# A change to a kernel

A Trainium2 kernel in raw Bass. Each change is traced through the code before it is run; then its result is given, and at the end why.

## The inputs

From the reference program:

~~~python
kernel_name = 'mk_macaron_d1_jaxref_r8_d94de5'
~~~

The reference program's inputs, by name, type and shape:

~~~text
L0_attn_x: float32 [4, 512, 128]
L0_attn_W_attn: float32 [384, 128]
L0_attn_b_attn: float32 [384]
L0_attn_W_proj: float32 [128, 128]
L0_attn_b_proj: float32 [128]
L0_ffn_wqkv: float32 [2, 128, 1536]
L0_ffn_q_scale: float32 [2, 64]
L0_ffn_k_scale: float32 [2, 64]
L0_ffn_wo: float32 [2, 512, 128]
L0_ffn_ln_g: float32 [2, 128]
L0_ffn_ln_b: float32 [2, 128]
L0_ffn_w1: float32 [2, 128, 682]
L0_ffn_b1: float32 [2, 682]
L0_ffn_w2: float32 [2, 341, 128]
L0_ffn_b2: float32 [2, 128]
~~~

## The kernel

This version passes the check below. Parts that the changes do not touch are left out, as marked.

~~~python
import math
import concourse.bass as bass
from concourse import mybir
from contextlib import ExitStack
import numpy as np
BATCH, SEQ, DIM = 4, 512, 128
HEADS, DH, WIN = 8, 64, 64
INNER = HEADS * DH
LAYERS = 2
HID = int(DIM * 4 * 2 / 3)
TILES = SEQ // 128
HB = [114, 114, HID - 228]
HO = [0, 114, 228]
NH, HD = 16, DIM // 16
BIG = -1e30
ARENA = 27216
C_ID, C_CEN, C_ONE, C_F = 0, 128, 256, 384
C_KEPT = C_F + 2 * SEQ
C_MF, C_MS, C_CS, C_CT = (C_KEPT + 128 * i for i in range(4))
C_COS = C_KEPT + 512
C_SIN = C_COS + 2 * SEQ // 2
C_ALL = C_SIN + 2 * SEQ // 2
V_B1, V_B2, V_G, V_B, V_Q, V_V, V_P, V_O = 0, 12, 14, 16, 18, 20, 21, 22
def b1_column(l, a, m):
    return V_B1 + 4 * m + 2 * l + a
def constants():
    c = np.zeros((128, C_ALL), np.float32)
# ... lines 28 to 60 left out
    c[:, C_F + SEQ:C_KEPT] = f
    return c
def macaron(nc, x, W_attn, b_attn, W_proj, b_proj, wqkv, q_scale, k_scale, wo, ln_g, ln_b,
            w1, b1, w2, b2, cst, out):
    F, BF = mybir.dt.float32, mybir.dt.bfloat16
    FR = mybir.dt.float32r
    ALU, ACT, AX = mybir.AluOpType, mybir.ActivationFunctionType, mybir.AxisListType.X
    ctx = ExitStack()
    with ctx:
        def sb(name, shape, dt=F):
            return ctx.enter_context(nc.sbuf_tensor(name, shape, dt))
        def sem(name):
            return ctx.enter_context(nc.semaphore(name))
        PS = ctx.enter_context(nc.psum_tensor("PS", [128, 8, 512], F))
# ... lines 75 to 79 left out
        C = sb("C", [128, C_KEPT])
# ... lines 81 to 105 left out
        def carve(*shape):
            n = int(np.prod(shape))
            v = arena[:, at[0]:at[0] + n]
            at[0] += n
            if len(shape) == 2:
                v = v.rearrange("p (a b) -> p a b", a=shape[0])
            if len(shape) == 3:
                v = v.rearrange("p (a b c) -> p a b c", a=shape[0], b=shape[1])
            if len(shape) == 4:
                v = v.rearrange("p (a b c d) -> p a b c d", a=shape[0], b=shape[1], c=shape[2])
            return v
        sq = carve(1024)
        nrm = carve(3, 16)
# ... lines 119 to 124 left out
        kT = carve(2, 4, 128)
        v_s = carve(4, INNER)
        vm = carve(2, INNER)
        p_s = carve(2, HEADS, 128)
        nmax = carve(2, HEADS)
# ... lines 130 to 136 left out
        V_SLOT = TILES * NH * (HD + 1) + 32
# ... lines 138 to 150 left out
        def stack(k, i):
            n = NH * SEQ // 2
            return (stacks_0, stacks_1)[k][:, i * n:(i + 1) * n]
        def v_slot(k):
            return (stacks_0, stacks_1)[k][:, NH * SEQ:]
        def v_heads(k):
            return v_slot(k)[:, 0:TILES * NH * (HD + 1)].rearrange("p (t h d) -> p t h d", t=TILES, h=NH)
        qstb, kstb = ([stack(k, i).bitcast(BF).rearrange("p (h t) -> p h t", h=NH) for k in range(2)]
                      for i in range(2))
# ... lines 160 to 167 left out
        CS = arena[:, beyond + 1024:beyond + 1024 + C_ALL - C_KEPT]
        scr = nc.dram_tensor("scr", (3, 2, 128, SEQ), BF, kind="Internal").ap()
        scrm = nc.dram_tensor("scrm", (3, NH, TILES, 128), BF, kind="Internal").ap()
# ... lines 171 to 185 left out
        bias_ps = sem("bias_ps")
        eps_set = sem("eps_set")
        zeroed = sem("zeroed")
        hi_done = sem("hi_done")
        h_ready = sem("h_ready")
        w_hi = sem("w_hi")
        w_split = sem("w_split")
        w_again = sem("w_again")
        qk_done = sem("qk_done")
        qkv_done = sem("qkv_done")
        sq_done = sem("sq_done")
        v_ready = sem("v_ready")
        ss_done = sem("ss_done")
        ssc_done = sem("ssc_done")
        lnq_done = sem("lnq_done")
        r_done = sem("r_done")
        qn_done = sem("qn_done")
        rots_done = sem("rots_done")
        rotc_done = sem("rotc_done")
        qr_done = sem("qr_done")
        kr_done = sem("kr_done")
        qktr_done = sem("qktr_done")
        qzhi_done = sem("qzhi_done")
        qzlo_done = sem("qzlo_done")
        kt_done = sem("kt_done")
        sclo_done = sem("sclo_done")
        sc_done = sem("sc_done")
        maxlo_done = sem("maxlo_done")
        max_done = sem("max_done")
        exp_done = sem("exp_done")
        rden_done = sem("rden_done")
        pn_done = sem("pn_done")
        pttr_done = sem("pttr_done")
        pta_done = sem("pta_done")
        ptd_done = sem("ptd_done")
        pv_done = sem("pv_done")
        oev_done = sem("oev_done")
        wo_done = sem("wo_done")
        z_done = sem("z_done")
        vm_done = sem("vm_done")
        cen_done = sem("cen_done")
        hc_done = sem("hc_done")
        csq_done = sem("csq_done")
        var_done = sem("var_done")
        lnr_done = sem("lnr_done")
        rstd_done = sem("rstd_done")
        hn_done = sem("hn_done")
        g_done = sem("g_done")
        gl_done = sem("gl_done")
        a_done = sem("a_done")
        u_done = sem("u_done")
        w2_done = sem("w2_done")
        y_ready = sem("y_ready")
        x_ready = sem("x_ready")
        out_ps = sem("out_ps")
        out_sb = sem("out_sb")
        stored = sem("stored")
        stack_rows = sem("stack_rows")
        m_qk = sem("m_qk")
        m_v = sem("m_v")
        m_vp = sem("m_vp")
        m_f = sem("m_f")
        m_p1 = sem("m_p1")
        m_r1 = sem("m_r1")
        m_p2 = sem("m_p2")
        m_p3 = sem("m_p3")
        m_sav = sem("m_sav")
        m_stk = sem("m_stk")
        m_s = sem("m_s")
        m_max = sem("m_max")
        m_t = sem("m_t")
        m_m1 = sem("m_m1")
        m_m2 = sem("m_m2")
        m_m3 = sem("m_m3")
        m_m4 = sem("m_m4")
        m_msav = sem("m_msav")
        m_st = sem("m_st")
        m_exp = sem("m_exp")
        m_pv = sem("m_pv")
        m_osb = sem("m_osb")
        m_ot = sem("m_ot")
        m_rec = sem("m_rec")
        m_yt = sem("m_yt")
        m_ytt = sem("m_ytt")
        m_ya = sem("m_ya")
        m_pr = sem("m_pr")
        m_hc = sem("m_hc")
        max_stacked = [sem(f"max_stacked{g}") for g in range(4)]
        def y_count(L, b):
            return (L + L // 2) * 4 + b + 1
        def y_after(L, b):
            return (L + 1 + L // 2) * 4 + b + 1
        def tile(L, b, j, back):
            while j < back:
                if isinstance(b, int) and b == 0:
                    if L % 2 == 0:
                        return None
                    L, b = L - 1, BATCH
                b, back = b - 1, back - 4
            return L, b, j - back
        def stages(L, b, j, live):
            return [(L, b, j) if live else None] + [tile(L, b, j, k) if live or j < k else None
                                                   for k in range(1, 5)]
        def late(t, n):
            return not isinstance(t[1], int) or num(t) >= n
        def num(t):
            L, b, j = t
            return 16 * L + 4 * b + j
        def norm_index(L, b):
            if L == 1 and isinstance(b, int) and b == BATCH - 1:
                return 12
            return (4 + 4 * L + b) if L < 2 else (SECOND_NORM + 4 + 4 * (L - 2) + b)
        def mid_norm(n):
            return 12 + n if n else 11
        SECOND_NORM = 16
        CENTRE_BANK, VARIANCE_BANK = (3, 4, 5, 6), (0, 1, 2, 7)
        PAIRS, LAG = 8 * BATCH, 4
        def slots(r):
            work = [None, None, None]
            if r % 2 == 0:
                if 1 <= r // 2 <= 4 * BATCH:
                    work[0] = ("max", r // 2 - 1)
                if r >= LAG + 2:
                    work[1:] = [("pv", (r - LAG - 2) // 2), ("o", (r - LAG - 2) // 2)]
            else:
                b = r // 8
                if r == 1:
                    work = [("centre", 1), ("variance", 1), None]
                if r % 8 == (3 if b == 0 else 1) and b + 1 < BATCH:
                    work = [("q", b + 1), ("k", b + 1), None]
                if r % 8 == 5 and b >= 1:
                    work = [("y", b - 1), ("project", b - 1), None]
                if r % 8 == 7 and b + 1 < BATCH:
                    work = [("v", b + 1), None, None]
                    if b + 2 < BATCH:
                        work[1:] = [("centre", b + 2), ("variance", b + 2)]
            return work
        ROUNDS = PAIRS + LAG
        ROUND = [("scores", 0), ("transposed", 0), ("scores", 1), ("slot", 0), ("scores", 2),
                 ("transposed", 1), ("scores", 3), ("slot", 1), ("transposed", 2), ("scores", 4), ("slot", 2)]
        TAIL = [("pv", 4 * BATCH - 1), ("o", 4 * BATCH - 1), ("y", BATCH - 1), ("project", BATCH - 1)]
        USES = [w for r in range(ROUNDS) for w in slots(r) if w is not None] + TAIL
        def bank_of(what, n):
            early = {"centre": 0, "variance": 1, "q": 0, "k": 1, "v": 2}
            return PS[:, early[what] if n == 0 and what in early else 7, :]
        def freed(what, n):
            return {"centre": (m_hc, n + 1), "variance": (lnr_done, mid_norm(n) + 1),
                    "q": (m_f, 2 * n + 1), "k": (m_f, 2 * n + 2), "v": (m_vp, n + 1),
                    "max": (m_m2, n + 1), "pv": (m_osb, n + 1), "o": (m_yt, n + 1),
                    "y": (m_ya, n + 1), "project": (x_ready, 4 + n + 1)}[what]
        def s_units(n):
            h = 2 * (n % 8)
            return [[(0, h, 3)], [(0, h, 2), (384, h, 0)], [(0, h + 1, 3)],
                    [(0, h + 1, 2), (384, h + 1, 0)], [(0, h, 1), (256, h + 1, 1)]]
        def st_units(n):
            h = 2 * (n % 8)
            return [[(0, 0, h, 0), (1, 0, h, 1), (1, 384, h, 3)],
                    [(2, 0, h + 1, 0), (3, 0, h + 1, 1), (3, 384, h + 1, 3)],
                    [(4, 0, h, 2), (4, 256, h + 1, 2)]]
# ... lines 345 to 371 left out
            load_rows.append((rows[V_Q + c:V_Q + c + 1, :].rearrange("o (d h) -> o d h", d=HD),
                              b_attn[c * DIM:(c + 1) * DIM].rearrange("(o h d) -> o d h", o=1, h=NH)))
        load_rows.append((rows[V_V:V_V + 1, :], b_attn[2 * DIM:3 * DIM].rearrange("(o n) -> o n", o=1)))
        load_rows.append((rows[V_P:V_P + 1, :], b_proj.rearrange("(o n) -> o n", o=1)))
        @block.sync
        def _(sp):
            for dst, src, b in load_x[0::2]:
                sp.dma_start(dst, src).then_inc(x_loaded[b], 16)
            for dst, src in load_first:
                sp.dma_start(dst, src).then_inc(first_loaded, 16)
            for dst, src in load_w1:
                sp.dma_start(dst, src).then_inc(w1_loaded, 16)
            for dst, src in load_rest:
                sp.dma_start(dst, src).then_inc(rest_loaded, 16)
            def stack_max(n):
                b, g = n // 4, n % 4
                sp.wait_ge(m_m4, n + 1)
                sp.dma_start(scrm[:, 4 * g:4 * g + 4, :, :].rearrange("i h q t -> (h q) i t"),
                             mpartb[0:16, :, :]).then_inc(m_msav, 16)
                sp.wait_ge(m_msav, 16 * (n + 1))
                sp.dma_start(qstb[b % 2][72:75, 4 * g:4 * g + 4, :],
                             scrm[:, 4 * g:4 * g + 4, :, :].rearrange("i h q t -> i h (q t)")
                             ).then_inc(max_stacked[g], 16)
            def save_parts(b):
                sp.wait_ge(m_p3, b + 1)
                sp.dma_start(scr.rearrange("i c p t -> p i c t"), partb).then_inc(m_sav, 16)
            def stack_parts(b):
                k = b % 2
                sp.wait_ge(m_sav, 16 * (b + 1))
                sp.wait_ge(zeroed, 2 + min(b, 1))
                if b >= 2:
                    sp.wait_ge(m_st, 24 * (b - 1))
                q, kk = (scr[:, c].rearrange("i (d h) t -> i d (h t)", h=NH) for c in range(2))
                for i in range(3):
                    r = slice(24 * i, 24 * i + 24)
                    sp.dma_start(stack(k, 1)[r, :].bitcast(BF), kk).then_inc(m_stk, 16)
                    sp.dma_start(stack(k, 0)[r, :].bitcast(BF),
                                 q[i:i + 1].broadcast_to((3, HD, NH * SEQ))).then_inc(m_stk, 16)
                sp.dma_start(stack(k, 0)[72:75, :], stack(k, 0)[76:79, :]).then_inc(m_stk, 16)
            save_parts(0)
            stack_parts(0)
            for n in range(4 * BATCH):
                b = n // 4 + 1
                if b < BATCH and n in (2, 5, 9):
                    save_parts(b)
                if b < BATCH and n in (2, 6, 10):
                    stack_parts(b)
                stack_max(n)
            sp.wait_ge(m_pv, 4 * BATCH - 4)
            for l in range(LAYERS):
                sp.dma_start(wq_in[:, l, :], wqkv[l]).then_inc(w_again, 16)
            for b in range(BATCH):
                sp.wait_ge(out_sb, b + 1)
                sp.dma_start(out[b].rearrange("(n p) f -> p n f", p=128),
                             otok[:, b, :].rearrange("p (n f) -> p n f", f=DIM)
                             ).then_inc(stored, 16)
            sp.wait_ge(stored, 16 * BATCH)
        @block.tensor
        def _(pe):
            mm, tr = nc.tensor.matmul, nc.tensor.transpose
            def q_product(t):
                (L, b, j), n = t, num(t)
                pe.wait_ge(h_ready, n + 1)
                if isinstance(b, int) and n in (0, 16, 32):
                    pe.wait_ge(w_split, n // 16 + 1)
                if isinstance(b, int) and n == 0:
                    pe.wait_ge(vecs_done, 1)
                if not (isinstance(b, int) and n == 0):
                    pe.wait_ge(qn_done, n)
                    pe.wait_ge(v_ready, n)
                split_product(qk_ps[:, 0:512], L, j, 0)
            def split_product(out, L, j, c):
                hi, lo = (h_in[:, j % 2, i, :].bitcast(FR) for i in range(2))
                w_hi, w_lo = (w[:, L % 2, 512 * c:512 * c + 512].bitcast(FR) for w in (wqkv_s, wq_low))
                mm(out, hi, w_hi, start=True, stop=False)
                mm(out, hi, w_lo, start=False, stop=False)
                return mm(out, lo, w_hi, start=False, stop=True)
            def kv_products(t):
                L, b, j = t
                split_product(qk_ps[:, 512:1024], L, j, 1).then_inc(qk_done, 1)
                split_product(v_ps, L, j, 2).then_inc(qkv_done, 1)
            def qk_transposes(t):
                (L, b, j), n = t, num(t)
                pe.wait_ge(qr_done, n + 1)
                pe.wait_ge(kr_done, n + 1)
                if isinstance(b, int) and n in (0, 32):
                    pe.wait_ge(hn_done, L // 2 * SECOND_NORM + 4)
                if not (isinstance(b, int) and n < 2):
                    pe.wait_ge(pta_done, n - 1)
                    pe.wait_ge(ptd_done, n - 1)
                for i in range(8):
                    last = tr(tr_ps[:, i * 128:(i + 1) * 128], qr[:, i * 128:(i + 1) * 128], ident)
                last.then_inc(qktr_done, 1)
            def scores(t):
                (L, b, j), n = t, num(t)
                k = j % 2
                if not (isinstance(b, int) and n == 0):
                    pe.wait_ge(exp_done, n)
                m = (mask_inner if j else mask_start).rearrange("p (o n) -> p o n", o=1)
                for c in range(2):
                    mm(sc_ps[:, c * 512:(c + 1) * 512].rearrange("p (h n) -> p h n", h=4), identb,
                       m.broadcast_to((128, 4, 128)), start=True, stop=False)
                pe.wait_ge(qzhi_done, n + 1)
                pe.wait_ge(qzlo_done, n + 1)
                pe.wait_ge(kt_done, n + 1)
                for c in range(2):
                    for h in range(4 * c, 4 * c + 4):
                        o = sc_ps[:, h * 128:(h + 1) * 128]
                        keys = kT[:, k, h // 2, :]
                        base = keys.offset
                        step = (1 - 2 * k) * 512 + 64
                        split = bass.AP(keys.tensor, base, [list(keys.ap[0]), [step, 2], [1, 64]])
                        mm(o[0:64].rearrange("p (a c) -> p a c", a=2), qz[:, h, 0:64], split,
                           start=False, stop=h % 4 == 3)
                        last = mm(o[64:128], qz[:, h, 64:128], keys, start=False, stop=h % 4 == 3)
                    last.then_inc(sc_done if c else sclo_done, 1)
            def p_transposes(t, newer, behind):
                n = num(t)
                pe.wait_ge(pn_done, n + 1)
                if newer is not None:
                    m = num(newer)
                    pe.wait_ge(qzhi_done, m + 1)
                    pe.wait_ge(qzlo_done, m + 1)
                    pe.wait_ge(kt_done, m + 1)
                if t[2] == 1 and behind is not None:
                    pe.wait_ge(y_ready, y_after(behind[0], behind[1]))
                for h in range(HEADS):
                    last = tr(tr_ps[:, h * 128:(h + 1) * 128], p_s[:, t[2] % 2, h, :], ident)
                last.then_inc(pttr_done, 1)
            def pv(t):
                (L, b, j), n = t, num(t)
                pe.wait_ge(pta_done, n + 1)
                pe.wait_ge(ptd_done, n + 1)
                pe.wait_ge(v_ready, n + 1)
                pe.wait_ge(vm_done, n + 1)
                if not (isinstance(b, int) and n == 0):
                    pe.wait_ge(z_done, n)
                for w in range(2):
                    for h in range(HEADS):
                        r, c = 64 * (h % 2), (h // 2) * 128 + 64 * w
                        val = v_s[:, j, :] if w else vm[:, j % 2, :]
                        last = mm(o_ps[r:r + 64, c:c + 64], val[:, h * 64:(h + 1) * 64],
                                  pT[:, h, 64 * w:64 * w + 64], start=True, stop=True)
                last.then_inc(pv_done, 1)
            def project(t):
                L, n = t[0], num(t)
                pe.wait_ge(oev_done, n + 1)
                for k in range(4):
                    last = mm(o_ps[:, 0:128], wo_s[:, L % 2, k, :], oT[:, k, :], start=k == 0, stop=k == 3)
                last.then_inc(wo_done, 1)
            def mlp_centre(t):
                L, b, _ = t
                pe.wait_ge(z_done, num(t) + 1)
                mm(o_ps, centre, zT[:, b, 0:SEQ], start=True, stop=True).then_inc(cen_done, 1)
            def mlp_variance(t):
                q = norm_index(t[0], t[1])
                pe.wait_ge(csq_done, q + 1)
                mm(o_ps, mean, nsq[:, 0, :], start=True, stop=True).then_inc(var_done, 1)
            def mlp(t, newest, live):
                L, b, _ = t
                q, nq, l = norm_index(L, b), 4 * L + b, L % 2
                g_ps, a_ps = (PS[:, 3, :], PS[:, 4, :], PS[:, 7, :]), (PS[:, 2, :], PS[:, 0, :], PS[:, 1, :])
                pe.wait_ge(hn_done, q + 1)
                for m in range(3):
                    if m == 0:
                        pe.wait_ge(exp_done, newest - 1 if live else newest + 1)
                    if m == 2 and live:
                        pe.wait_ge(oev_done, newest - 2)
                    o = HID + HO[m]
                    mm(g_ps[m][0:HB[m]], w1_s[:, l, o:o + HB[m]], hn[:, :], start=True,
                       stop=True).then_inc(g_done, 1)
                for m in range(3):
                    if m == 0:
                        pe.wait_ge(v_ready, newest + 1)
                    if m == 1:
                        pe.wait_ge(qn_done, newest + 1)
# ... lines 548 to 556 left out
            def step(L, b, j, live=True):
                t0, t1, t2, t3, t4 = stages(L, b, j, live)
                mlp_due = t4 is not None and j == 3
                if t2 is not None:
                    scores(t2)
                if t4 is not None:
                    project(t4)
                if t3 is not None:
                    p_transposes(t3, t2, tile(L, b, j, 5) if j == 0 else None)
                if t0 is not None:
                    q_product(t0)
# ... lines 568 to 581 left out
            def output(b):
                pe.wait_ge(x_ready, 12 + b + 1)
                for i in range(TILES):
                    last = tr(PS[:, b, i * 128:(i + 1) * 128], xT[:, b, i * 128:(i + 1) * 128], ident)
                last.then_inc(out_ps, 1)
            def bank7(what, n):
                i = USES.index((what, n))
                if i:
                    pe.wait_ge(*freed(*USES[i - 1]))
# ... lines 591 to 649 left out
            def st_unit(n, i):
                k = (n // 8) % 2
                if i == 0 and n % 2 == 0:
                    pe.wait_ge(max_stacked[n // 2 % 4], 16 * (n // 8 + 1))
                if n:
                    pe.wait_ge(m_exp, 3 * (n - 1) + i + 1)
                for bank, col, h, kt in st_units(n)[i]:
                    w = SEQ - 128 * kt
                    mm(PS[:, bank, col:col + w], kstb[k][0:96, h, 128 * kt:128 * kt + 128],
                       qstb[k][0:96, h, 128 * kt:SEQ], start=True, stop=False)
                    last = mm(PS[:, bank, col:col + 128], identb, mask_kq, start=False, stop=True)
                last.then_inc(m_st, 1)
            def drain(block_no, j):
                if j == 0:
                    pe.wait_ge(qn_done, 32 * (block_no + 1))
                    pe.wait_ge(v_ready, 32 * (block_no + 1))
                if block_no == 0:
                    for what in {0: ["centre"], 1: [], 2: ["variance"], 3: ["q", "k", "v"]}[j]:
# ... lines 668 to 697 left out
            def norm_centre(b, wait_x):
                pe.wait_ge(x_ready, wait_x + b)
                mm(PS[:, CENTRE_BANK[b], :], centre, xT[:, b, :], start=True, stop=True).then_inc(cen_done, 1)
            def norm_mean(b, base):
                pe.wait_ge(csq_done, base + b + 1)
                mm(PS[:, VARIANCE_BANK[b], :], mean, nsq[:, b, :], start=True, stop=True).then_inc(var_done, 1)
            def small_vectors():
                pe.wait_ge(rows_loaded, 16 * len(load_rows))
                pe.wait_ge(lnr_done, 4)
                tr(PS[:, 2, 0:22], rows[:, :], ident[0:22, 0:22]).then_inc(vecs_ps, 1)
# ... lines 708 to 741 left out
                        s_unit(r, i)
                    if kind == "transposed" and r >= LAG:
                        st_unit(r - LAG, i)
                    if kind == "slot" and work[i] is not None:
                        slot(*work[i])
            slot(*TAIL[0])
            for b in range(3):
                norm_centre(b, 9)
            slot(*TAIL[1])
            for b in range(3):
                norm_mean(b, SECOND_NORM)
            slot(*TAIL[2])
            slot(*TAIL[3])
            norm_centre(3, 9)
            norm_mean(3, SECOND_NORM)
            layers(1)
            output(3)
        @block.scalar
        def _(act):
            A = nc.scalar.activation
            nc.scalar.preload_act_table_set("natural_log_exp_and_others")
            for dst, src, b in load_x[1::2]:
                act.dma_start(dst, src).then_inc(x_loaded[b], 16)
            def scale_w1():
                act.wait_ge(bias_ps, 1)
                for l in range(LAYERS):
                    A(w1_s[:, l, :], w1_s[:, l, :], ACT.Copy, scale=vecs[:, V_G + l:V_G + l + 1]).then_inc(
                        scaled, 1)
            def squares(t):
                n = num(t)
                act.wait_ge(qk_done, n + 1)
                if not isinstance(t[1], int) or n:
                    act.wait_ge(ss_done, n)
                A(sq, qk_ps, ACT.Square).then_inc(sq_done, 1)
            def v_evict(t):
                n = num(t)
                act.wait_ge(qkv_done, n + 1)
                if not isinstance(t[1], int) or n >= 4:
                    act.wait_ge(pv_done, n - 3)
                    act.wait_ge(vm_done, n - 2)
                A(v_s[:, t[2], :], v_ps, ACT.Copy).then_inc(v_ready, 1)
            def norms_of_heads(t):
                n = num(t)
                act.wait_ge(ssc_done, n + 1)
                A(nrm[:, 2, :], nrm[:, 1, :], ACT.Ln, scale=65536.0).then_inc(lnq_done, 1)
                act.wait_ge(lnq_done, n + 1)
                if not isinstance(t[1], int) or n:
                    act.wait_ge(qn_done, n)
                A(rn, nrm[:, 2, :], ACT.Exp, scale=-0.5).then_inc(r_done, 1)
            def q_upper(t):
                n = num(t)
                act.wait_ge(qktr_done, n + 1)
                if isinstance(t[1], int) and n == 0:
                    act.wait_ge(zeroed, 1)
                else:
                    act.wait_ge(sc_done, n)
                A(qz[64:128, 1::2, :], tr_ps[64:128, 0:512].rearrange("p (h n) -> p h n", h=4),
                  ACT.Copy).then_inc(qzhi_done, 1)
            def k_evict(t):
                n = num(t)
                act.wait_ge(qktr_done, n + 1)
                if late(t, 1):
                    act.wait_ge(sc_done, n)
                A(kT[:, t[2] % 2, :, :], tr_ps[:, 512:1024].rearrange("p (h n) -> p h n", h=4),
                  ACT.Copy).then_inc(kt_done, 1)
            def softmax(t, heads):
                (L, b, j), n = t, num(t)
                k = j % 2
                act.wait_ge(max_done if heads[0] else maxlo_done, n + 1)
                if heads[0] == 0 and (not isinstance(b, int) or n >= 2):
                    act.wait_ge(pttr_done, n - 1)
                    act.wait_ge(rden_done, n - 1)
                for h in heads:
                    last = A(p_s[:, k, h, :], sc_ps[:, h * 128:(h + 1) * 128], ACT.Exp,
                             bias=nmax[:, k, h:h + 1], accum_out=den[:, k, h:h + 1])
                if heads[-1] == HEADS - 1:
                    last.then_inc(exp_done, 1)
            def pt_evict(t):
                n = num(t)
                act.wait_ge(pttr_done, n + 1)
                if not isinstance(t[1], int) or n:
                    act.wait_ge(pv_done, n)
                A(pT[:, 0:4, :], tr_ps[:, 0:512].rearrange("p (h n) -> p h n", h=4),
                  ACT.Copy).then_inc(pta_done, 1)
            def o_evict(t):
                n = num(t)
                act.wait_ge(pv_done, n + 1)
                if not isinstance(t[1], int) or n:
                    act.wait_ge(wo_done, n)
                A(oT, o_ps.rearrange("p (k n) -> p k n", k=4), ACT.Copy).then_inc(oev_done, 1)
            def log_deviation(q, src, k):
                act.wait_ge(var_done, q + 1)
                if not isinstance(q, int) or q:
                    act.wait_ge(hn_done, q - k)
                A(rstd[:, k, :], src, ACT.Ln, bias=cc[:, 0:1]).then_inc(lnr_done, 1)
            def inverse_deviation(q, k):
                act.wait_ge(lnr_done, q + 1)
                A(rstd[:, k, :], rstd[:, k, :], ACT.Exp, scale=-0.5).then_inc(rstd_done, 1)
            def block_deviations(base, batches):
                for b in batches:
                    log_deviation(base + b, PS[:, VARIANCE_BANK[b], :], b)
                    inverse_deviation(base + b, b)
            def norm_square(b, base):
                act.wait_ge(cen_done, base + b + 1)
                A(nsq[:, b, :], PS[:, CENTRE_BANK[b], :], ACT.Square).then_inc(csq_done, 1)
            def mlp_squares(t):
                q = norm_index(t[0], t[1])
                act.wait_ge(hc_done, 4 * t[0] + t[1] + 1)
                A(nsq[:, 0, :], hc[:, :], ACT.Square).then_inc(csq_done, 1)
            def mlp(t):
                L, b, _ = t
                nq = 4 * L + b
                for m in range(3):
                    act.wait_ge(g_done, 3 * nq + m + 1)
                    if not (isinstance(nq, int) and nq == 0):
                        act.wait_ge(w2_done, nq)
                    A(u_s[0:HB[m], m, :], PS[0:HB[m], (3, 4, 7)[m], :], ACT.Gelu,
                      bias=vecs[0:HB[m], b1_column(L % 2, 1, m):b1_column(L % 2, 1, m) + 1]).then_inc(gl_done, 1)
                nc.scalar.preload_act_table_set("natural_log_exp_and_others")
            def step(L, b, j, live=True):
                t0, t1, t2, t3, t4 = stages(L, b, j, live)
                mlp_due = t4 is not None and j == 3
                if t2 is not None:
                    softmax(t2, range(0, 4))
                    softmax(t2, range(4, 8))
                if t3 is not None:
                    pt_evict(t3)
# ... lines 869 to 886 left out
            def slot(what, n):
# ... lines 888 to 898 left out
                if what == "v":
                    act.wait_ge(m_v, n + 1)
                    if n < 2:
                        act.wait_ge(zeroed, 2 + n)
                    if n >= 2:
                        act.wait_ge(m_pv, 4 * (n - 1))
# ... lines 905 to 917 left out
            def second_part(b):
                act.wait_ge(m_r1, b + 1)
                A(partb[:, 1, :, :], qkf, ACT.Copy).then_inc(m_p2, 1)
            def exp_unit(n, i):
                k = 2 * (n % 3)
                act.wait_ge(m_st, 3 * n + i + 1)
                if i == 0 and n >= 3:
                    act.wait_ge(m_pv, (n - 3) // 2 + 1)
                if i < 2:
                    A(pe_s[:, k + i, 0:1024], PS[:, 2 * i:2 * i + 2, :].rearrange("p a n -> p (a n)"),
                      ACT.Exp).then_inc(m_exp, 1)
                else:
                    A(pe_s[:, k:k + 2, 1024:1280], PS[:, 4, :].rearrange("p (a n) -> p a n", a=2),
                      ACT.Exp).then_inc(m_exp, 1)
            def drain(block_no, j):
                if block_no == 0:
                    for what in {0: [], 1: ["centre"], 2: [], 3: ["variance", "v", "k"]}[j]:
                        slot(what, 0)
                    if j == 3:
                        second_part(0)
                elif j:
                    output(j - 1)
            def output(b):
                act.wait_ge(out_ps, b + 1)
                A(otok[:, b, :], PS[:, b, :], ACT.Copy).then_inc(out_sb, 1)
            def layers(block_no):
                for L in (2 * block_no, 2 * block_no + 1):
                    for j in range(4):
                        step(L, 0, j)
                        if L == 0 and j == 1:
                            scale_w1()
                    with act.Fori(1, BATCH) as b:
                        for j in range(4):
                            step(L, b, j)
                for j in range(4):
                    drain(block_no, j)
                    step(L, BATCH, j, live=False)
            act.wait_ge(eps_set, 1)
            for b in range(BATCH + 1):
                if b < BATCH:
                    norm_square(b, 0)
                if b:
                    block_deviations(0, [b - 1])
            layers(0)
            for r in range(ROUNDS):
                work = slots(r)
                for i in range(3):
                    if LAG <= r < PAIRS + LAG:
                        exp_unit(r - LAG, i)
                    if work[i] is not None:
                        slot(*work[i])
                if r in (4, 10, 18):
                    second_part(r // 8 + 1)
            slot(*TAIL[0])
            for b in range(3):
                norm_square(b, SECOND_NORM)
            slot(*TAIL[2])
            block_deviations(SECOND_NORM, range(3))
            norm_square(3, SECOND_NORM)
            block_deviations(SECOND_NORM, [3])
            layers(1)
            output(3)
        @block.vector
        def _(dve):
            V = nc.vector
            def low_part(t):
                (L, b, j), n = t, num(t)
                dve.wait_ge(hi_done, n + 1)
                V.tensor_tensor(h_in[:, j % 2, 1, :].bitcast(FR), yT[:, b, 128 * j:128 * j + 128],
                                h_in[:, j % 2, 0, :], ALU.subtract).then_inc(h_ready, 1)
            def sum_squares(t):
                n = num(t)
                dve.wait_ge(sq_done, n + 1)
                V.reduce_sum(nrm[:, 0, :], sq.rearrange("p (g d) -> p g d", d=DH), AX).then_inc(ss_done, 1)
                dve.wait_ge(ss_done, n + 1)
                if not isinstance(t[1], int) or n:
                    dve.wait_ge(lnq_done, n)
                V.tensor_scalar(nrm[:, 1, :], nrm[:, 0, :], 1e-24, None, ALU.max).then_inc(ssc_done, 1)
            def copy_v(t):
                (L, b, j), n = t, num(t)
                dve.wait_ge(v_ready, n + 1)
                if not isinstance(b, int) or n >= 2:
                    dve.wait_ge(pv_done, n - 1)
                V.tensor_copy(vm[0:64, j % 2, :], v_s[0:64, j, :])
                V.tensor_copy(vm[64:128, j % 2, :], v_s[64:128, (j + 3) % 4, :]).then_inc(vm_done, 1)
            def normalise(t):
                n, k = num(t), t[2] % 2
                dve.wait_ge(r_done, n + 1)
                if late(t, 1):
                    dve.wait_ge(rots_done, n)
                    dve.wait_ge(rotc_done, n)
                V.tensor_tensor(qn.rearrange("p (g d) -> p g d", d=DH),
                                qk_ps.rearrange("p (g d) -> p g d", d=DH),
                                rn.rearrange("p (g o) -> p g o", o=1).broadcast_to((128, 16, DH)),
                                ALU.mult).then_inc(qn_done, 1)
            def rotate(t):
                (L, b, j), n = t, num(t)
                k = j % 2
                dve.wait_ge(qn_done, n + 1)
                if isinstance(b, int) and n in (0, 16):
                    dve.wait_ge(tables_done, L + 1)
                if late(t, 1):
                    dve.wait_ge(qr_done, n)
                    dve.wait_ge(kr_done, n)
                V.tensor_tensor(rc.rearrange("p (c h d) -> p c h d", c=2, h=HEADS),
                                qn.rearrange("p (c h d) -> p c h d", c=2, h=HEADS),
                                cosT[:, L % 2, j, :, :].rearrange("p c (o d) -> p c o d", o=1)
                                .broadcast_to((128, 2, HEADS, DH)), ALU.mult).then_inc(rotc_done, 1)
            def rotated_rest(t):
                n, k = num(t), t[2] % 2
                dve.wait_ge(rotc_done, n + 1)
                dve.wait_ge(rots_done, n + 1)
                if late(t, 1):
                    dve.wait_ge(qktr_done, n)
                V.tensor_tensor(qr[:, 256:1024], rc[:, 256:1024], rs[:, 256:1024],
                                ALU.add).then_inc(kr_done, 1)
            def q_lower(t):
                n = num(t)
                dve.wait_ge(qktr_done, n + 1)
                if isinstance(t[1], int) and n == 0:
                    dve.wait_ge(zeroed, 1)
                else:
                    dve.wait_ge(sc_done, n)
                V.tensor_copy(qz[0:64, 0::2, :],
                              tr_ps[0:64, 0:512].rearrange("p (h n) -> p h n", h=4)).then_inc(qzlo_done, 1)
            def row_max(t, half):
                n, k, h = num(t), t[2] % 2, slice(4 * half, 4 * half + 4)
                dve.wait_ge(sc_done if half else sclo_done, n + 1)
                if not half and (not isinstance(t[1], int) or n >= 2):
                    dve.wait_ge(exp_done, n - 1)
                V.reduce_max(nmax[:, k, h], PS[:, 3 + half, :].rearrange("p (h n) -> p h n", h=4), AX,
                             negate=True).then_inc(max_done if half else maxlo_done, 1)
            def reciprocal(t):
                n, k = num(t), t[2] % 2
                dve.wait_ge(exp_done, n + 1)
                if not isinstance(t[1], int) or n >= 2:
                    dve.wait_ge(pn_done, n - 1)
                V.reciprocal(rden[:, k, :], den[:, k, :]).then_inc(rden_done, 1)
            def pt_evict(t):
                n = num(t)
                dve.wait_ge(pttr_done, n + 1)
                if not isinstance(t[1], int) or n:
                    dve.wait_ge(pv_done, n)
                V.tensor_copy(pT[:, 4:8, :],
                              tr_ps[:, 512:1024].rearrange("p (h n) -> p h n", h=4)).then_inc(ptd_done, 1)
            def residual(t):
                (L, b, j), n = t, num(t)
                dve.wait_ge(wo_done, n + 1)
                lo, up = slice(128 * j, 128 * j + 128), slice(128 * j + 1, 128 * j + 129)
                V.tensor_tensor(zT[0:64, b, lo], o_ps[0:64, 0:128], yT[0:64, b, lo], ALU.add)
                V.tensor_tensor(zT[64:128, b, up], o_ps[64:128, 0:128], yT[64:128, b, up],
                                ALU.add).then_inc(z_done, 1)
            def mlp_copy(t):
                nq = 4 * t[0] + t[1]
                q = norm_index(t[0], t[1])
                dve.wait_ge(cen_done, q + 1)
                V.tensor_copy(hc[:, :], o_ps).then_inc(hc_done, 1)
            def mlp_norm(t):
                q = norm_index(t[0], t[1])
                dve.wait_ge(rstd_done, q + 1)
                V.tensor_tensor(hn[:, :], hc[:, :], rstd[:, 0, :], ALU.mult).then_inc(hn_done, 1)
# ... lines 1079 to 1092 left out
            def block_norm(q, b):
                dve.wait_ge(rstd_done, q + 1)
                bank = CENTRE_BANK[b]
                V.tensor_tensor(yT[0:64, b, 0:SEQ], PS[0:64, bank, :], rstd[0:64, b, :], ALU.mult)
                V.tensor_tensor(yT[64:128, b, 1:SEQ + 1], PS[64:128, bank, :], rstd[64:128, b, :],
                                ALU.mult).then_inc(hn_done, 1)
                dve.wait_ge(hn_done, q + 1)
                V.engine_nop().then_inc(y_ready, 1)
            def tables(l):
                for j in range(TILES):
                    cos, sin = (CS[:, o - C_KEPT + 128 * j:o - C_KEPT + 128 * j + 128]
                                .rearrange("p (c d) -> p c d", c=2) for o in (C_COS, C_SIN))
                    V.tensor_tensor(cosT[:, l, j, :, :], cos, qks[:, l, :, :], ALU.mult)
                    for half in range(2):
                        d, e = slice(32 * half, 32 * half + 32), slice(32 - 32 * half, 64 - 32 * half)
                        last = V.tensor_tensor(sinT[:, l, j, :, d], sin[:, :, d], qks[:, l, :, e], ALU.mult)
                last.then_inc(tables_done, 1)
            def split_w(l):
                V.tensor_copy(wqkv_s[:, l, :].bitcast(FR), wq_in[:, l, :]).then_inc(w_hi, 1)
                dve.wait_ge(w_hi, l + 1)
                V.tensor_tensor(wq_low[:, l, :].bitcast(FR), wq_in[:, l, :], wqkv_s[:, l, :],
                                ALU.subtract).then_inc(w_split, 1)
            def masks():
                V.tensor_copy(cb[:, 0, :], ident)
                V.tensor_copy(cb[:, 1:5, :], CS[:, 0:512].rearrange("p (i n) -> p i n", i=4)).then_inc(
                    masks_done, 1)
            def weights():
                dve.wait_ge(w_ps, 1)
                for c in range(2):
                    V.tensor_copy(wqkT[:, c, :].rearrange("p (d h) -> p h d", d=HD),
                                  PS[:, 7, c * 128:(c + 1) * 128].rearrange("p (h d) -> p h d", d=HD))
                V.tensor_copy(wqkT[:, 2, :], PS[:, 7, 256:384])
                V.tensor_copy(wpT[:, :], PS[:, 7, 384:512]).then_inc(w_done, 1)
            def fold():
                dve.wait_ge(bias_ps, 1)
                dve.wait_ge(vecs_done, 1)
                for m in range(3):
                    r, c = slice(0, HB[m]), slice(4 * m, 4 * m + 4)
                    V.tensor_tensor(vecs[r, c], vecs[r, c], PS[r, 3, c], ALU.add)
                V.tensor_tensor(vecs[:, V_O:V_O + 1], vecs[:, V_P:V_P + 1], PS[:, 3, 12:13],
                                ALU.add).then_inc(folded, 1)
            def step(L, b, j, live=True):
                t0, t1, t2, t3, t4 = stages(L, b, j, live)
                mlp_due = t4 is not None and j == 3
                if t0 is not None and j == 0:
                    low_part(t0)
                first_step = live and j == 0 and L % 2 == 0 and isinstance(b, int) and b == 0
                if first_step:
                    block_norm(L // 2 * SECOND_NORM + 1, 1)
                    if L == 0:
                        masks()
                        tables(0)
                    else:
                        block_norm(L // 2 * SECOND_NORM + 2, 2)
                if t2 is not None:
                    row_max(t2, 0)
                    row_max(t2, 1)
                if mlp_due:
                    residual(t4)
                if t1 is not None:
                    rotate(t1)
                if t3 is not None:
                    pt_evict(t3)
                if mlp_due:
                    mlp_copy(t4)
                if t1 is not None:
                    rotated_rest(t1)
                if t4 is not None and not mlp_due:
                    residual(t4)
                if t2 is not None:
                    reciprocal(t2)
                if t0 is not None and not mlp_due:
                    sum_squares(t0)
                if t1 is not None:
                    q_lower(t1)
                if mlp_due:
                    mlp_norm(t4)
                    if t0 is not None:
                        sum_squares(t0)
                if t0 is not None and j < 3:
                    low_part((L, b, j + 1))
                if t2 is not None:
                    copy_v(t2)
                if t0 is not None:
                    normalise(t0)
                if first_step:
                    if L == 0:
                        block_norm(L // 2 * SECOND_NORM + 2, 2)
                    block_norm(L // 2 * SECOND_NORM + 3, 3)
                if mlp_due:
                    mlp(t4)
            def add_half(b, k):
                dve.wait_ge(y_ready, y_after(2 * k + 1, b))
                V.scalar_tensor_tensor(xT[0:64, b, :], yT[0:64, b, 0:SEQ], 0.5, xT[0:64, b, :],
                                       ALU.mult, ALU.add)
                V.scalar_tensor_tensor(xT[64:128, b, :], yT[64:128, b, 1:SEQ + 1], 0.5, xT[64:128, b, :],
                                       ALU.mult, ALU.add).then_inc(x_ready, 1)
            def slot(what, n):
                bank, g = bank_of(what, n), n % 4
                if what == "variance":
                    q = mid_norm(n)
                    dve.wait_ge(rstd_done, q + 1)
                    if n:
                        dve.wait_ge(m_v, n)
                    V.tensor_tensor(hn[:, :], hc[:, :], rstd[:, 0, :], ALU.mult).then_inc(hn_done, 1)
                if what in ("q", "k"):
                    c = 0 if what == "q" else 1
                    dve.wait_ge(m_qk, 2 * n + c + 1)
                    if n:
                        dve.wait_ge(m_p3, n)
                    V.scalar_tensor_tensor(qkf[:, c, :], bank, vecs[:, V_Q + c:V_Q + c + 1],
                                           C[:, C_F + c * SEQ:C_F + (c + 1) * SEQ], ALU.add,
                                           ALU.mult).then_inc(m_f, 1)
                if what == "max":
                    t = bank[0:16, 0:128]
                    dve.wait_ge(m_t, n + 1)
                    if n:
                        dve.wait_ge(m_msav, 16 * n)
                    V.tensor_scalar(mpartb[0:16, 0, :], t, -1.0, None, ALU.mult).then_inc(m_m1, 1)
                    dve.wait_ge(m_m1, n + 1)
                    V.scalar_tensor_tensor(mres[0:16, :], t, -1.0, mpartb[0:16, 0, :], ALU.mult,
                                           ALU.subtract).then_inc(m_m2, 1)
# ... lines 1215 to 1252 left out
            def drain(block_no, j):
                if j == 0:
                    for b in range(3):
                        add_half(b, block_no)
                if block_no == 0 and j == 3:
                    for what in ("variance", "q", "k"):
                        slot(what, 0)
                    dve.wait_ge(m_v, 1)
# ... lines 1261 to 1307 left out
        def _(pool):
            P = nc.gpsimd
            def high_part(t):
                (L, b, j), n = t, num(t)
                hi, y = h_in[:, j % 2, 0, :], yT[:, b, 128 * j:128 * j + 128]
                pool.wait_ge(y_ready, y_count(L, b))
                if late(t, 2):
                    pool.wait_ge(qkv_done, n - 1)
                P.tensor_copy(hi.bitcast(FR), y).then_inc(hi_done, 1)
            def sine_part(t):
                (L, b, j), n = t, num(t)
                pool.wait_ge(qn_done, n + 1)
                if isinstance(b, int) and n in (0, 16):
                    pool.wait_ge(tables_done, L + 1)
                if late(t, 1):
# ... lines 1323 to 1334 left out
            def rotated_q(t):
                n = num(t)
                pool.wait_ge(rotc_done, n + 1)
                pool.wait_ge(rots_done, n + 1)
                if late(t, 1):
                    pool.wait_ge(qktr_done, n)
                P.tensor_tensor(qr[:, 0:256], rc[:, 0:256], rs[:, 0:256],
                                ALU.add).then_inc(qr_done, 1)
            def normalise(t):
                n, k = num(t), t[2] % 2
                pool.wait_ge(rden_done, n + 1)
                P.tensor_tensor(p_s[:, k, :, :], p_s[:, k, :, :],
                                rden[:, k, :].rearrange("p (h o) -> p h o", o=1).broadcast_to((128, HEADS, 128)),
                                ALU.mult).then_inc(pn_done, 1)
            def step(L, b, j, live=True):
                t0, t1, t2, t3, t4 = stages(L, b, j, live)
                if t0 is not None and j == 0:
                    high_part(t0)
                if t1 is not None:
                    sine_part(t1)
                    rotated_q(t1)
                if t2 is not None:
                    normalise(t2)
                if t0 is not None and j < 3:
                    high_part((L, b, j + 1))
            def set_slot(k):
                P.memset(stack(k, 0)[64:96, :], 0.0)
                P.memset(kstb[k][64:96, :, :], 1.0).then_inc(stack_rows, 1)
                pool.wait_ge(stack_rows, k + 1)
                P.memset(v_slot(k)[:, TILES * NH * (HD + 1):], 0.0)
                P.memset(v_heads(k)[:, :, :, HD:HD + 1], 1.0).then_inc(zeroed, 1)
            def zero_layers():
                P.memset(qz, 0.0)
                P.memset(kT, 0.0)
                P.memset(v_s[:, 3, :], 0.0).then_inc(zeroed, 1)
            def drain(block_no, j):
                if block_no == 0 and j == 0:
                    pool.wait_ge(pn_done, 16 * 2 - 2)
                    pool.wait_ge(qkv_done, 16 * 2)
                    set_slot(0)
            def layers(block_no):
                for L in (2 * block_no, 2 * block_no + 1):
                    for j in range(4):
                        step(L, 0, j)
                    with pool.Fori(1, BATCH) as b:
                        for j in range(4):
                            step(L, b, j)
                for j in range(4):
                    drain(block_no, j)
                    step(L, BATCH, j, live=False)
# ... lines 1385 to 1390 left out
            def parts(b):
                pool.wait_ge(m_p1, b + 1)
                P.tensor_tensor(qkf, qkf, partb[:, 0, :, :], ALU.subtract).then_inc(m_r1, 1)
                pool.wait_ge(m_p2, b + 1)
                P.tensor_tensor(partb[:, 2, :, :], qkf, partb[:, 1, :, :], ALU.subtract).then_inc(m_p3, 1)
# ... lines 1396 to 1406 left out
_INS = ['L0_attn_x', 'L0_attn_W_attn', 'L0_attn_b_attn', 'L0_attn_W_proj', 'L0_attn_b_proj',
        'L0_ffn_wqkv', 'L0_ffn_q_scale', 'L0_ffn_k_scale', 'L0_ffn_wo', 'L0_ffn_ln_g', 'L0_ffn_ln_b',
        'L0_ffn_w1', 'L0_ffn_b1', 'L0_ffn_w2', 'L0_ffn_b2']
def kernel(**inputs):
# ... lines 1411 to 1416 left out
    for name in _INS:
        a = _np.ascontiguousarray(inputs[name])
        arrays[f"in_{name}_dram"] = a
        args.append(nc.dram_tensor(f"in_{name}_dram", a.shape, _mybir.dt.from_np(a.dtype), kind="ExternalInput").ap())
    c = constants()
    arrays["constants_dram"] = c
    args.append(nc.dram_tensor("constants_dram", c.shape, _mybir.dt.float32, kind="ExternalInput").ap())
    args.append(nc.dram_tensor("out_0_dram", (BATCH, SEQ, DIM), _mybir.dt.float32, kind="ExternalOutput").ap())
    macaron(nc, *args)
    r = _run(nc, [arrays], core_ids=[0])
    return r.results[0]["out_0_dram"]
~~~

## The check

Each version is built for the chip and then run in the instruction-level simulator with its race detector on. The run must end, and the outputs must be finite and agree with the reference within bounds. A version can fail by a data race, a semaphore race, a deadlock, NaN or inf, wrong values, a read of memory that it has not written, or a refusal by the build. The simulator fills memory that was never written with NaN and refuses most reads of bytes that still belong to an earlier tile. The race detector takes semaphore waits and drains, with what follows from them, as order. Queue order serves between TensorE's matmuls and transposes, except in the row-tile case below; on another engine it does not order a compute instruction's write after an earlier compute instruction's read, whatever the distance. It also counts as data races, when nothing orders them, two engines on one PSUM bank and 32-partition quadrant, reads included; two matmuls from different row tiles of one tiling mode into one bank and quadrant; and two Pool instructions in which different Q7 cores both read or both write the same 16 partitions, the cores being counted from each operand's start partition. A wait on an engine's compute instruction covers its earlier compute instructions. Most reads of SBUF or PSUM bytes last written under another tensor's name are refused, padding included.

## Change 1, to the kernel above

~~~diff
--- before.py
+++ after.py
@@ -408,6 +408,16 @@
                     sp.dma_start(stack(k, 0)[r, :].bitcast(BF),
                                  q[i:i + 1].broadcast_to((3, HD, NH * SEQ))).then_inc(m_stk, 16)
                 sp.dma_start(stack(k, 0)[72:75, :], stack(k, 0)[76:79, :]).then_inc(m_stk, 16)
+            def window_values(n):
+                j = n % 4
+                sp.wait_ge(v_ready, n + 1)
+                if n >= 2:
+                    sp.wait_ge(pv_done, n - 1)
+                sp.dma_start(vm[0:64, j % 2, :], v_s[0:64, j, :]).then_inc(vm_done, 16)
+                sp.dma_start(vm[64:128, j % 2, :], v_s[64:128, (j + 3) % 4, :]).then_inc(vm_done, 16)
+            sp.wait_ge(zeroed, 1)
+            for n in range(8 * BATCH):
+                window_values(n)
             save_parts(0)
             stack_parts(0)
             for n in range(4 * BATCH):
@@ -420,6 +430,9 @@
             sp.wait_ge(m_pv, 4 * BATCH - 4)
             for l in range(LAYERS):
                 sp.dma_start(wq_in[:, l, :], wqkv[l]).then_inc(w_again, 16)
+            sp.wait_ge(zeroed, 4)
+            for n in range(8 * BATCH, 16 * BATCH):
+                window_values(n)
             for b in range(BATCH):
                 sp.wait_ge(out_sb, b + 1)
                 sp.dma_start(out[b].rearrange("(n p) f -> p n f", p=128),
@@ -503,7 +516,7 @@
                 pe.wait_ge(pta_done, n + 1)
                 pe.wait_ge(ptd_done, n + 1)
                 pe.wait_ge(v_ready, n + 1)
-                pe.wait_ge(vm_done, n + 1)
+                pe.wait_ge(vm_done, 32 * (n + 1))
                 if not (isinstance(b, int) and n == 0):
                     pe.wait_ge(z_done, n)
                 for w in range(2):
@@ -778,7 +791,7 @@
                 act.wait_ge(qkv_done, n + 1)
                 if not isinstance(t[1], int) or n >= 4:
                     act.wait_ge(pv_done, n - 3)
-                    act.wait_ge(vm_done, n - 2)
+                    act.wait_ge(vm_done, 32 * (n - 2))
                 A(v_s[:, t[2], :], v_ps, ACT.Copy).then_inc(v_ready, 1)
             def norms_of_heads(t):
                 n = num(t)
@@ -993,13 +1006,6 @@
                 if not isinstance(t[1], int) or n:
                     dve.wait_ge(lnq_done, n)
                 V.tensor_scalar(nrm[:, 1, :], nrm[:, 0, :], 1e-24, None, ALU.max).then_inc(ssc_done, 1)
-            def copy_v(t):
-                (L, b, j), n = t, num(t)
-                dve.wait_ge(v_ready, n + 1)
-                if not isinstance(b, int) or n >= 2:
-                    dve.wait_ge(pv_done, n - 1)
-                V.tensor_copy(vm[0:64, j % 2, :], v_s[0:64, j, :])
-                V.tensor_copy(vm[64:128, j % 2, :], v_s[64:128, (j + 3) % 4, :]).then_inc(vm_done, 1)
             def normalise(t):
                 n, k = num(t), t[2] % 2
                 dve.wait_ge(r_done, n + 1)
@@ -1171,8 +1177,6 @@
                         sum_squares(t0)
                 if t0 is not None and j < 3:
                     low_part((L, b, j + 1))
-                if t2 is not None:
-                    copy_v(t2)
                 if t0 is not None:
                     normalise(t0)
                 if first_step:
~~~

### Trace

1. The diff, hunk by hunk.
- SP, before `save_parts(0)`: `window_values(n)` issues two DMAs per tile, `v_s` to `vm`, each `.then_inc(vm_done, 16)`. It runs for n = 0..31 after `sp.wait_ge(zeroed, 1)`.
- SP, after the `w_again` loads: `zeroed` 4, then n = 32..63.
- PE `pv`: the wait becomes `vm_done, 32 * (n + 1)`.
- ACT `v_evict`: the wait becomes `vm_done, 32 * (n - 2)`.
- DVE: `copy_v` is removed, with its waits on `v_ready` n+1 and `pv_done` n-1.
- DVE `step`: the call on t2 is removed.

2. Operands. `vm[0:64, j % 2, :]` and `v_s[0:64, j, :]` are both SBUF, 64 partitions by 512 fp32, with no cast. A DMA from SP may do this. For the upper half, partitions 64:128 are used on both sides. `n % 4` equals j, since `num` is 16L + 4b + j. The shapes are legal.

3. Counts. Each tile adds 16 + 16 = 32, so after tiles 0..n have all landed `vm_done` is 32(n+1). `pv(0)` waits 32, `pv(17)` waits 576 and `pv(63)` waits 2048, the final total. `v_evict(4)` waits 64, which is tiles 0 and 1. The totals match the waits, so nobody waits for a value that never comes.

4. Can SP stall the layers? The first wait is `zeroed` 1, given by `zero_layers`. Tile 0 then needs `v_ready` 1. Tile 2 needs `v_ready` 3 and `pv_done` 1. `pv(0)` needs `vm_done` 32 from tile 0, already issued. Tile 31 needs `v_ready` 32 and `pv_done` 30, that is `pv(29)`, which needs `vm_done` 960 from tiles 0..29, all earlier in SP's queue. The printed waits of these steps need nothing from `save_parts(0)`, which follows. No cycle appears in block 0.

5. Block 1. Tile 32 waits `zeroed` 4. The printed increments are one per `zero_layers` and one per `set_slot`. `stack_parts` waits for 2 and 3, so 4 fits a second `zero_layers`. That call lies in the left-out pool lines and is not guessed at. The `out_sb` waits come after tile 63, and its gate `pv_done` 62 does not need the stores.

6. Data slots, assuming for now that a wait on `vm_done` really means that those tiles landed. `vm` slot n%2 was last read by `pv(n-2)`, and `pv_done` n-1 covers it. `v_s` slot j at tile n is overwritten by `v_evict(n)`. Its DMA readers are tile n-4 (lower half) and tile n-3 (upper half, since (j+3)%4 of n-3 is slot j of n-4). `vm_done` 32(n-2) stands for tiles 0..n-3, which is the right set. The intended protection is correct in arithmetic.

7. Does the count name those tiles? The question is whether tile n+1's DMAs can be in flight while tile n's have not finished. Take n = 4. `window_values(5)` waits:
- `v_ready` 6. `v_evict(5)` waited `vm_done` 32*3 = 96, tiles 0..2, and `pv_done` 2.
- `pv_done` 4, which is `pv(3)`. It waited `vm_done` 128, tiles 0..3.

Neither waits on tile 4's two DMAs. SP itself has no wait on `vm_done` anywhere in `window_values`. So tile 4's pair and tile 5's pair may be in flight together, all four incrementing `vm_done`.

8. Who can be fooled? `pv(4)` waits 160. With tiles 0..3 landed the count is 128. It needs 32 more, and tile 4's lower DMA (16) plus early engine increments of tile 4's upper DMA and of tile 5's DMAs can supply them while tile 4's upper DMA is still moving. `pv(4)` would then read `vm[64:128, 0, :]` while it is being written. The Trainium skill, in "DMA: Bandwidth & Descriptors", says that completion is not FIFO per issuing engine, and that two in-flight DMAs sharing one semaphore let a later one's engine completions fill the count. Being on one SP queue therefore gives no order that makes a count of 160 name tile 4's pair.

9. The first trips show it already. `window_values(0)` needs `v_ready` 1, and `window_values(1)` needs only `v_ready` 2, having no `pv_done` wait because n < 2. `v_evict(1)` has no `vm_done` wait either. Hence tile 1's DMAs follow tile 0's with nothing requiring tile 0 to land. `pv(0)` waiting 32 can be met by any mixture of four increments of 16. `pv(0)` happens around step 3, well after both issues, so in time the data has probably landed. The ordering, however, is not established by the waits.

10. The ACT wait. For n = 4, `v_evict(4)` waits 64, meant for tiles 0 and 1. By then tile 2 may be issued (`v_ready` 3 and `pv_done` 1), and its increments may replace tile 1's. `v_evict(4)` overwrites `v_s` slot 0, which tile 1's upper DMA reads. The same fault gives a possible unordered write after read.

11. Does the existing code tolerate such sharing elsewhere? `m_msav` is waited for after each save before SP goes on. `stored` and the loads with printed waits, `stored` at 16*BATCH and `rows_loaded` at its full length, are waited for at their total, where no extra increment exists. `m_stk` of batch 1 follows stack work of batch 0 through `stack_max(0)` and `m_m4`; its readers lie in left-out lines. The new wait on a running count with a later pair free to increment is of another kind.

12. Waits removed with `copy_v`. DVE loses `v_ready` and `pv_done`. `normalise` keeps `r_done`, `pt_evict` keeps `pttr_done` and `pv_done`, and `residual` keeps `wo_done`. PE's `pv` lost an indirect wait on DVE, but keeps `ptd_done` and `z_done`. `mlp_copy`'s read of `o_ps` is behind the PE through `cen_done`, and the PE's next write of `o_ps` is behind that read through `hc_done` and `csq_done`. No further hole shows in the printed lines.

13. Weighing. Counts, slots and queue progress hold, so deadlock is unlikely. The fault is on `vm_done`: from tiles 0 and 1 onward, the wait for 32(n+1) can be met by increments of the next tile's DMAs, which nothing orders against it. This holds on every schedule as an ordering fact, whatever the actual timing. A data race on `vm` or `v_s` is its consequence and would be met only as a second report. Values would probably come out right. The forecast is a semaphore race on `vm_done`.

Verdict before the run: it fails with a semaphore race (chance of passing: 6 in 100).

### Result

The version failed with a semaphore race.

~~~text
SemaphoreRace: PE (I-658) waits for semaphore $157 vm_done >= 32, which can be met by SP (I-76) (incremented it to 16), SP (I-77) (incremented it to 32) and also by SP (I-79) (incremented it to 48), SP (I-80) (incremented it to 64): on hardware the wait may pass after either.
~~~

## Trying a fix

Steps 7 to 9 found this fault. The PE's I-658 is `pv(0)` waiting for 32; SP's I-76 and I-77 are tile 0's pair (16, 32), I-79 and I-80 tile 1's (48, 64). SP must wait for `vm_done` 32n before issuing tile n; this also mends step 10's ACT wait.

~~~diff
--- before.py
+++ after.py
@@ -411,4 +411,6 @@
             def window_values(n):
                 j = n % 4
+                if n:
+                    sp.wait_ge(vm_done, 32 * n)
                 sp.wait_ge(v_ready, n + 1)
                 if n >= 2:
~~~

Tile n's increments now follow all 32n earlier ones, so every wait on a multiple of 32, in `pv` and in `v_evict`, counts exactly the tiles it names. SP's new wait needs only DMAs already issued, so it adds no cycle. The remaining risks are `zeroed` 4, which likely rests on a left-out second `zero_layers`, and an order that DVE's `copy_v` gave in left-out lines. A pass is likely. Chance of passing: 85 in 100.

The patched version passed the check.

The run confirms the repair in the simulator; the patched version was not run on a chip. It cures the fault, and `v_evict`'s wait with it, but gives up all overlap between the copies of consecutive tiles. "SP must wait" is too strong: a semaphore per `vm` slot, with `v_evict` waiting on both, should also serve by the printed waits. The forecast's second `zero_layers` and the orders in left-out lines were guesses; the pass shows that `zeroed` 4 is reached and that the check finds no order missing.

## Why change 1 failed

The reason behind the message is in the Trainium skill's "DMA: Bandwidth & Descriptors": completion is not FIFO per issuing engine, so a count shared by transfers in flight, if it is short of their total, does not say which have landed. A later increment is safe once it is ordered after those that the wait counts, or after the wait itself. Before the change the in-order Vector queue gave that order, with one increment per tile. A run on a chip could read stale values: that page reports stale partitions from such sharing. This kernel was not run there.

The trace in hindsight. The forecast was right. Step 7 decided it by finding no SP wait on `vm_done`; step 9 reached the reported pair of tiles. Step 5's second `zero_layers` and step 9's "around step 3" rested on left-out lines, and step 13's "Values would probably come out right" is a guess that no run tested. Step 13's "onward" is too wide: block 0's `pv(31)` comes before block 1's `kv_products` in the PE's queue, so tile 32's increments follow its wait, and `pv(63)` has no next tile. The result settles the semaphore doubt at `pv(0)`. The patched version supports the slot arithmetic of step 6 and the absence of deadlock in steps 4 and 5. Step 10's overwrite of `v_s` slot 0 was not reported separately; in the patched version the same SP wait closes it.

To carry over. When copies move from an in-order engine to DMAs that count on one running semaphore, check for each wait whether the next transfer can be issued before the awaited one has landed. If it can, order the next issue after the earlier count, by a wait of its own or through an instruction that has waited for that count, or use a separate semaphore per in-flight slot with a wait that holds each slot's reuse until its full count has been seen.
